# Gated cross-attention and sampled feed-forward layer over 128-row tiles

A Trainium2 kernel in raw Bass, and a series of changes to it. Each change is traced through the code, then its result is given.

The kernel runs as separate instruction streams for the sync, GpSimd, Scalar, Vector and Tensor engines, ordered by `wait_ge` and `then_inc` on named semaphores. A setup phase projects the context to values and keys and folds them with the output and query weights; it walks the list `VISITS`, in which each visit but a `PASS` takes a pair of PSUM banks given by `ROUND = [0, 4, 6, 2]`. Power-of-two scales come from absolute maxima kept in columns of `red`: `part` fills one column, `largest` waits for `PARTS[m]` increments of `parts_ready[m]` and reduces the columns of `parts_of(m)` into `amax`, and `spread` with `power_of_two` turns that into a scale. Afterwards `steps` carries 128-row tiles through scores, a softmax with maxima, attention and the feed-forward products, using high and low halves of each operand.

## The inputs

The reference program's inputs, by name, type and shape:

~~~text
x: float32 [4, 2048, 512]
ctx_768: float32 [4, 77, 384]
g_xattn: float32 [1]
g_ffn: float32 [1]
L0_xattn_Wq: float32 [512, 1024]
L0_xattn_Wk: float32 [384, 1024]
L0_xattn_Wv: float32 [384, 1024]
L0_xattn_Wo: float32 [1024, 512]
L0_xattn_bo: float32 [512]
L0_ffn_W: float32 [8, 512, 512]
L0_ffn_b: float32 [8, 512]
L0_ffn_logits: float32 [8]
L0_ffn_u: float32 [8]
~~~

## The kernel

This version passes the check below. Parts that the changes do not touch are left out, as marked.

~~~python
from contextlib import ExitStack
import concourse.bass as bass
from concourse import mybir
ALU = mybir.AluOpType
ACT = mybir.ActivationFunctionType
AX = mybir.AxisListType
F32 = mybir.dt.float32
F16 = mybir.dt.float16
U32 = mybir.dt.uint32
P = 128
HEADS = 16
DH = 64
EPS = 1e-5
FOLD_BITS = 7
XN_BITS = 8
PROB_BITS = 14
WF_BITS = 12
FLOOR = 1e-15
def flamingo_layer(nc, x, ctx_in, g_xattn, g_ffn, wq, wk, wv, wo, bo, ffn_w, ffn_b, logits, u, out):
    B, SQ, D = x.shape
    _, J, CD = ctx_in.shape
    ID = HEADS * DH
    HJ = HEADS * J
    NOPS = ffn_w.shape[0]
    KT = D // P
    CT = CD // P
    HP = ID // P
    BJ = B * J
    JS = J - 1
    HS = HEADS * JS
    BS = B * JS
    NQ = SQ // P
    NC = -(-HJ // P)
    PW = 2 * J
    CORE = DH
    REST = J - CORE
    MAIN = HEADS * CORE // P
    BODY = (NC - 1) * P
    TAIL = HJ - BODY
    TH = TAIL // 2
    LOW = NC * P
    KEYS = 2 * NC * P
    SIDE = 4 * P
    FOURS = HP // 2
    assert BODY == (MAIN + 1) * P and TAIL % 2 == 0 and TAIL + TH <= P
    HB = 512 // J
    BANKS = [(h, min(h + HB, HEADS)) for h in range(0, HEADS, HB)]
    NT = B * NQ
    RING = 2 * B
    FIRST = 6
    LOOPS = (NT - 2 - FIRST) // RING
    HD = D // 2
    PAIRS = NT // 2 - 1
    PRODUCTS = 7
    assert B == 4 and D == 512 and len(BANKS) == 3 and (NT - 2 - FIRST) % RING == 0
    with ExitStack() as stack:
        def sb(name, shape, dt=F32):
            return stack.enter_context(nc.sbuf_tensor(name, shape, dt))
        def sem(name):
            return stack.enter_context(nc.semaphore(name))
        class Carve:
            def __init__(self, base):
                self.base, self.at = base, 0
            def take(self, words):
                self.at += words
                return self.base[:, self.at - words:self.at]
        A_WORDS = B * HJ
# ... lines 68 to 84 left out
        MAIN_WORDS = B * 2 * MAIN * D // 2
# ... lines 86 to 91 left out
        def at(start, words):
            return work[:, start:start + words]
# ... lines 94 to 133 left out
                   at(D + HP * BJ, 2 * BS).rearrange("p (e n) -> p e n", e=2)]
        assert c.at <= x2T_at and D + HP * BJ + 2 * BS <= RING * D
        free = x2T_at + KT * D
        v_stage = [at(start, 2 * D).rearrange("p (e n) -> p e n", e=2) for start in (x2T_at, free)]
        side_stage = [at(start, B * HEADS * REST).rearrange("p (b n) -> p b n", b=B) for start in (x2T_at + 2 * D, free)]
        assert free + 2 * D <= 16592 - D and 2 * D + B * HEADS * REST <= KT * D
        pick_area = sb("pick_area", [P, 88])
        pick, pick_idx = pick_area[0:1, 0:80], pick_area[0:1, 80:88].bitcast(U32)
        cst = sb("cst", [P, 32])
        stats = sb("stats", [P, 64])
        red = sb("red", [P, 64])
        VV, WO, KK, WQ, WF = range(5)
        FROM = [0, 6, 11, 16, 19]
        PARTS = [5, 4, 4, 2, 1]
        amax, top, pow2, rcp = red[:, 24:29], red[:, 29:34], red[:, 34:39], red[:, 39:44]
        scale_v, scale_q, scale_f, back_o = red[:, 44:45], red[:, 45:46], red[:, 46:47], red[:, 47:48]
        def part_of(m, n):
            return red[:, FROM[m] + n:FROM[m] + n + 1]
        def parts_of(m):
            return red[:, FROM[m]:FROM[m] + PARTS[m] + 1]
        exp_scale, o_scale, f_scale = cst[:, 0:1], cst[:, 1:2], cst[:, 2:3]
        gates, gate_in = cst[:, 4:6], cst[:, 6:8]
        neg_half, eps, neg_one = cst[:, 8:9], cst[:, 9:10], cst[:, 13:14]
        nexp_scale, rcp_bo, bo_scale = cst[:, 10:11], cst[:, 11:12], cst[:, 12:13]
        rsum = cst[:, 16:32]
        bn1, mv1, rstd1, ve1, nm1, nmean1 = stats[:, 0:6], stats[:, 6:8], stats[:, 8:9], stats[:, 9:10], stats[:, 10:11], stats[:, 11:12]
# ... lines 160 to 162 left out
        banks = stack.enter_context(nc.psum_tensor("banks", [P, 8, 512], F32))
        S_BANKS = 4
# ... lines 165 to 213 left out
        def tile(o, m, lag):
            return o + (m + lag) // RING, (m + lag) % RING
        def valid(o):
            return not isinstance(o, int) or 0 <= o < NT // RING
        def nth(o, m, per=1):
            return o * (RING * per) + m * per
        def nth_pair(o, m, per=1):
            return o * (RING // 2 * per) + m // 2 * per
        def number(o, m):
            return o * RING + m if isinstance(o, int) else None
        def is_tile(o, m, *n):
            return number(o, m) in n
        def positive(o, m, back):
            return not isinstance(o, int) or o * RING + m - back >= 0
        def paired(o, m):
            return not isinstance(o, int) or 0 <= o * RING + m < 2 * PAIRS
        def rows_of(o, m):
            return m % B, bass.ds((o * 2 + m // B) * P, P)
        GROUPS = 4
# ... lines 233 to 240 left out
        def operand(i):
            g, j = ((0, 0), (0, 1), (2, 0), (1, 0), (3, 0), (1, 1), (2, 1))[i]
            return group_place(g)[:, :, j]
        def lone_bank(n, half):
            return banks[:, 2 * (n - 2 * PAIRS) + half, 0:HD]
        AS_LOADED, AS_SUMMED = (0, 1, 6), (4, 3, 2, 5)
        def xn_place(o, m):
            return room_b if is_tile(o, m, 0, 1) else xn_late
        def xT_place(o, m):
            return xT_second if is_tile(o, m, 1) else xT
        PIECES = [(0, 2), (2, 3)]
        EARLY = BANKS[1][1] * CORE // P
        def turned_early(o, m):
            return is_tile(o, m, 0, NT - 1)
        def heads_of(piece):
            return BANKS[piece[0]][0], BANKS[piece[1] - 1][1]
        def probs_place(o, m):
            return pT_last if is_tile(o, m, NT - 1) else pT
        def s_bank(m, k):
            h0, h1 = BANKS[k]
            return banks[:, (3 * m + k) % S_BANKS, HB * JS - (h1 - h0) * JS:HB * JS]
# ... lines 262 to 268 left out
            with eng.Fori(0, LOOPS) as o:
                for n in range(RING):
                    step(*tile(o, FIRST, n))
            for n in range(FIRST + LOOPS * RING, NT + 2):
                step(*tile(0, 0, n))
        UNITS = KT * HP
        VALUES = B * FOURS
        ROUND = [0, 4, 6, 2]
        STAGED_VALUES = [3, 6, 9, 12, 14]
        STAGED_KEYS = [3, 7, 11, 15, 19, 23, 30]
        V_GROUPS = [(0, 2), (2, 4), (4, 6), (6, 7), (7, 8)]
        PROJECT, REMAINDER, VALUE, SPREAD, TURN, KEY, PASS = range(7)
        VISITS = [(PROJECT, 0), (PROJECT, 1), (PROJECT, 2), (REMAINDER, 0), (VALUE, 0), (PROJECT, 3), (REMAINDER, 1), (VALUE, 1),
                  (SPREAD, 0), (TURN, 0), (REMAINDER, 2), (VALUE, 2), (REMAINDER, 3), (KEY, 0), (KEY, 1), (VALUE, 3), (TURN, 1),
                  (PASS, 0), (KEY, 2), (KEY, 3), (VALUE, 4), (PASS, 1), (KEY, 4), (KEY, 5), (VALUE, 5), (TURN, 2), (KEY, 6), (KEY, 7), (VALUE, 6),
                  (KEY, 8), (KEY, 9), (VALUE, 7), (TURN, 3), (KEY, 10), (KEY, 11), (VALUE, 8), (KEY, 12), (KEY, 13), (VALUE, 9),
                  (KEY, 14), (KEY, 15)]
        for n in range(10, VALUES):
            VISITS += [(VALUE, n)] + [(KEY, v) for v in (16 + (n - 10) * 8 // 6, 17 + (n - 10) * 8 // 6) if v < 16 + (n - 9) * 8 // 6]
        VISITS += [(KEY, v) for v in range(UNITS - HP, UNITS)]
        assert [n for kind, n in VISITS if kind == KEY] == list(range(UNITS))
        assert sorted(ROUND[VISITS.index((KEY, v)) % len(ROUND)] for v in (UNITS - HP, UNITS - HP + 1)) == [0, 2]
        def place_of(kind, n=0):
            return VISITS.index((kind, n))
        def pair_of(kind, n=0):
            return ROUND[place_of(kind, n) % len(ROUND)]
        def visited_last(place):
            last = place - len(ROUND)
            return visited_last(last) if last >= 0 and VISITS[last][0] == PASS else last
        LAST_FOLDED = (1, 2, 3, 0)
        def key_unit(v):
            return (1 + v % 2, v // 2) if v < 2 * HP else ((v // HP + 1) % KT, v % HP)
        def staged(n):
            return n in STAGED_VALUES
        def staged_before(n):
            return sum(m < n for m in STAGED_VALUES)
        def key_staged(v):
            return v in STAGED_KEYS
        def key_staged_before(v):
            return sum(key_staged(n) for n in range(v))
        def highs_after(n):
            return n + 1 - staged_before(n + 1)
        def key_highs_after(v):
            return v + 1 - key_staged_before(v + 1)
        def pair_banks(first):
            return banks[:, first:first + 2, 0:BS].rearrange("p e (b j) -> p b j e", b=B)
        def pair_of_stage(stage):
            return stage.rearrange("p e (b j) -> p b j e", b=B)
        def place_of_head(n):
            return n // 4 * 4 + n // 2 % 2 + n % 2 * 2
# ... lines 319 to 323 left out
        def value_chunks(n, s):
            return vw[:, n // FOURS, s, 2 * (n % FOURS):2 * (n % FOURS) + 2, :]
        def probs_of(h0, h1):
            first = (h0 * J - BANKS[2][0] * J) % HJ
            return probs[:, first:first + (h1 - h0) * J]
        def by_head(ap):
            return ap.rearrange("p (h n) -> p h n", n=J)
        def by_core(ap):
            return ap.rearrange("p (h n) -> p h n", n=CORE)
        def by_rest(ap):
            return ap.rearrange("p (h n) -> p h n", n=REST)
        def low(lo, value, scale, hi):
            return nc.vector.scalar_tensor_tensor(out=lo, in0=value, scalar=scale, in1=hi, op0=ALU.mult, op1=ALU.subtract)
        @block.sync
        def _(sp):
            for n in range(2):
                half = slice(n * B // 2, (n + 1) * B // 2)
                sp.dma_start(ctx_raw[:, half, :], ctx_in[half, :, :].rearrange("b j n -> j b n")).then_inc(ctx_loaded[n], 16)
            for k in range(CT):
                sp.dma_start(wv_raw[:, k, :], wv[k * P:(k + 1) * P, :]).then_inc(wv_loaded[k], 16)
            sp.dma_start(pick[0:1, 0:NOPS], logits.rearrange("(a n) -> a n", a=1)).then_inc(small_loaded, 16)
            sp.dma_start(pick[0:1, 8:8 + NOPS], u.rearrange("(a n) -> a n", a=1)).then_inc(small_loaded, 16)
# ... lines 346 to 361 left out
            def due(semaphore, count):
                sp.wait_ge(semaphore, count)
                sp.sem_inc(turn_due, 1)
# ... lines 365 to 377 left out
            def turn_group(g, last=False):
                sp.dma_start_transpose(group_place(g).rearrange("p s j k n -> p (s j k) n"),
                                       group_stage(g, last).rearrange("p s n -> p (s n)")).then_inc(last_turned if last else x2T_turned, 16)
# ... lines 381 to 493 left out
        def _(pool):
# ... lines 495 to 571 left out
            def step(o, m):
# ... lines 573 to 581 left out
                if valid(o2) and m % 2 == 1 and paired(o2, m2):
                    pair = nth_pair(o2, m2, GROUPS)
                    left, right = slice(0, HD), slice(HD, D)
                    if positive(o2, m2, 2):
                        pool.wait_ge(x2_lo, pair)
                    nc.gpsimd.tensor_tensor(room_c, room_b[:, left], room_b[:, right], ALU.add).then_inc(x2_summed, 1)
                    pool.wait_ge(x2_summed, pair + 1)
                    nc.gpsimd.tensor_tensor(room_b[:, left], room_a[:, left], room_b[:, left], ALU.subtract).then_inc(x2_summed, 1)
                    pool.wait_ge(x2_summed, pair + 2)
                    pool.wait_ge(x2_lo, pair + 1)
                    nc.gpsimd.tensor_tensor(room_a[:, left], room_c, room_a[:, left], ALU.subtract).then_inc(x2_summed, 1)
                    pool.wait_ge(x2_summed, pair + 3)
                    nc.gpsimd.tensor_tensor(room_a[:, right], room_a[:, right], room_a[:, left], ALU.subtract).then_inc(x2_summed, 1)
                if valid(o2):
                    if is_tile(o2, m2, 0):
# ... lines 597 to 606 left out
        def _(act):
            for b in range(B):
                act.wait_ge(ctxT_done, b + 1)
                nc.scalar.copy(ctxT[:, :, b * J:(b + 1) * J],
                               banks[:, b, 0:CT * J].rearrange("p (k n) -> p k n", k=CT)).then_inc(ctxT_copied, 1)
            act.wait_ge(small_loaded, 32)
            act.wait_ge(pick_step, 2)
            nc.scalar.activation(pick[0:1, 24:32], pick[0:1, 16:24], ACT.Exp, accum_out=pick[0:1, 32:33]).then_inc(pick_step, 1)
            act.wait_ge(pick_step, 3)
            nc.scalar.activation(pick[0:1, 33:34], pick[0:1, 32:33], ACT.Ln).then_inc(pick_step, 1)
# ... lines 617 to 627 left out
            def x_high(o1, m1):
                act.wait_ge(xn_ready, nth(o1, m1) + 1)
                if positive(o1, m1, 1):
                    act.wait_ge(xT_turned, nth(o1, m1, 16))
                nc.scalar.activation(xs[:, 0, :], xn_place(o1, m1), ACT.Copy, scale=2.0 ** XN_BITS).then_inc(x_hi, 1)
            for h0, h1 in V_GROUPS:
                act.wait_ge(v_done, h1)
                nc.scalar.copy(vT[:, h0:h1, :], banks[:, h0:h1, 0:BJ]).then_inc(v_copied, 1)
            def copy_k(n):
                act.wait_ge(k_done, 2 * n + 2)
                nc.scalar.copy(kT[:, 2 * n:2 * n + 2, :],
                               banks[:, pair_of(PROJECT, n):pair_of(PROJECT, n) + 2, 0:BS]).then_inc(k_copied, 1)
            copy_k(0)
            act.wait_ge(scale_v_ready, 1)
            act.wait_ge(v_copied, len(V_GROUPS))
            nc.scalar.activation(vT[:, 5:HP, :], vT[:, 5:HP, :], ACT.Copy, scale=scale_v).then_inc(v_scaled_end, 1)
            def side_copied(t):
                act.wait_ge(side_done, 2 * (t + 1))
                if t == 0:
                    act.wait_ge(parts_ready[WF], 1)
                if t >= 2:
                    act.wait_ge(side_lo, 4 * (t - 1))
                for e in range(2):
                    place = side_stage[t % 2].rearrange("p b (i e m) -> p b i e m", i=FOURS, e=2)[:, :, :, e, :]
                    value = banks[:, pair_of(REMAINDER, t) + e, 0:B * HP * REST].rearrange("p (b i m) -> p b i m", b=B, i=FOURS)
                    nc.scalar.copy(place, value).then_inc(side_staged, 1)
            def value_high(n):
                first = pair_of(VALUE, n)
                act.wait_ge(v_folded, 4 * (n + 1))
                if n >= VALUES - FOURS:
                    act.wait_ge(side_turned, 16 * KT)
                if staged(n):
                    m = staged_before(n)
                    if m == 1:
                        act.wait_ge(side_lo, 4 * KT)
                    if m >= 2:
                        act.wait_ge(v_stage_lo, m - 1)
                    nc.scalar.copy(v_stage[m % 2], banks[:, first:first + 2, :]).then_inc(v_staged, 1)
                else:
                    nc.scalar.copy(value_chunks(n, 0), banks[:, first:first + 2, :]).then_inc(vw_hi, 1)
            def key_high(v):
                k, h = key_unit(v)
                first = pair_of(KEY, v)
                act.wait_ge(a_done, 2 * (v + 1))
                if key_staged(v):
                    n = key_staged_before(v)
                    if n >= 2:
                        act.wait_ge(k_stage_lo, n - 1)
                    nc.scalar.copy(k_stage[n % 2], banks[:, first:first + 2, 0:BS]).then_inc(k_staged, 1)
                else:
                    nc.scalar.copy(pair_of_heads(k, 0, h), pair_banks(first)).then_inc(a_hi, 1)
            def copy_q(n):
                first = pair_of(TURN, n)
                act.wait_ge(wqT_done, 2 * n + 2)
                act.wait_ge(scale_q_ready, 1)
                nc.scalar.activation(wqT[:, 2 * n:2 * n + 2, :], banks[:, first:first + 2, :], ACT.Copy, scale=scale_q).then_inc(wqT_copied[n % 2], 1)
            for kind, n in VISITS:
                if kind == PROJECT and n > 0:
                    copy_k(n)
                if kind == REMAINDER:
                    side_copied(n)
                if kind == VALUE:
                    value_high(n)
                if kind == KEY:
                    key_high(n)
                if kind == TURN and n % 2 == 1:
                    copy_q(n)
                if (kind, n) == (VALUE, 2):
                    x_normalized(0, 0)
                if (kind, n) == (REMAINDER, 3):
                    x_high(0, 0)
            act.wait_ge(exp_scale_ready, 2)
            def exponentials(o, m, k):
# ... lines 701 to 705 left out
                for h in range(h0, h1):
                    place = place_of_head(h)
                    nc.scalar.activation(probs_of(place, place + 1), s_heads(m, k)[:, h - h0, :], ACT.Exp,
                                         bias=nmx[:, h:h + 1], scale=exp_scale, accum_out=sums[:, place:place + 1]).then_inc(exp_done, 1)
            def probs_high(o, m, n):
                h0, h1 = heads_of(PIECES[n])
# ... lines 712 to 724 left out
            def group_high(g, value, last=False):
                nc.scalar.activation(group_stage(g, last)[:, 0, :], value, ACT.Copy, scale=2.0 ** XN_BITS).then_inc(x2_hi, 1)
# ... lines 727 to 748 left out
            def corner_high():
                act.wait_ge(corner_loaded, 16)
                nc.scalar.activation(corner_split[:, 0], corner_raw, ACT.Copy, scale=scale_f).then_inc(corner_hi, 1)
# ... lines 752 to 800 left out
        def _(dve):
# ... lines 802 to 804 left out
            dve.wait_ge(pick_step, 1)
            nc.vector.tensor_scalar(shifted_logits, draw_logits, pick[0:1, 34:35], None, ALU.subtract).then_inc(pick_step, 1)
            dve.wait_ge(pick_step, 6)
            nc.vector.tensor_scalar(pick[0:1, 56:64], shifted_logits, pick[0:1, 33:34], None, ALU.subtract).then_inc(pick_step, 1)
            dve.wait_ge(pick_step, 7)
            nc.vector.tensor_tensor(pick[0:1, 64:72], pick[0:1, 56:64], pick[0:1, 48:56], ALU.subtract).then_inc(pick_step, 1)
            dve.wait_ge(pick_step, 8)
            nc.vector.max(pick[0:1, 72:80], pick[0:1, 64:72]).then_inc(pick_step, 1)
            dve.wait_ge(pick_step, 9)
            nc.vector.max_index(pick_idx[0:1, :], pick[0:1, 72:80], pick[0:1, 64:72]).then_inc(idx_ready, 1)
            def part(m, n, data):
                return nc.vector.tensor_reduce(part_of(m, n), data, AX.XY, ALU.max, apply_absolute_value=True).then_inc(parts_ready[m], 1)
            def largest(m):
                dve.wait_ge(parts_ready[m], PARTS[m])
                nc.vector.reduce_max(amax[:, m:m + 1], parts_of(m), AX.X).then_inc(amax_ready[m], 1)
            def power_of_two(m, bank, at=0):
                dve.wait_ge(amax_spread[m], 1)
                nc.vector.reduce_max(top[:, m:m + 1], banks[:, bank, at:at + P], AX.X).then_inc(pow_step[m], 1)
                dve.wait_ge(pow_step[m], 1)
                nc.vector.tensor_scalar(pow2[:, m:m + 1].bitcast(U32), top[:, m:m + 1].bitcast(U32), 0x7F800000, None,
                                        ALU.bitwise_and).then_inc(pow_step[m], 1)
                dve.wait_ge(pow_step[m], 2)
                nc.vector.reciprocal(rcp[:, m:m + 1], pow2[:, m:m + 1]).then_inc(pow_step[m], 1)
            def x_moments(o1, m1):
                dve.wait_ge(x_loaded[m1], o1 * 16 + 16)
                nc.vector.bn_stats(bn1, xr[:, m1, :]).then_inc(x_stats, 1)
            def x_variance():
                nc.vector.bn_aggr(mv1, bn1).then_inc(x_var, 1)
            def x_low(o1, m1):
                dve.wait_ge(x_hi, nth(o1, m1) + 1)
                low(xs[:, 1, :], xn_place(o1, m1), 2.0 ** XN_BITS, xs[:, 0, :]).then_inc(x_lo, 1)
            def value_part(n):
                dve.wait_ge(v_copied, n + 1)
                part(VV, n, vT[:, V_GROUPS[n][0]:V_GROUPS[n][1], :])
            def key_part(n):
                dve.wait_ge(k_copied, n + 1)
                part(KK, n, kT[:, 2 * n:2 * n + 2, :])
            dve.wait_ge(floor_set, 1)
            for n in range(4):
                dve.wait_ge(wo_loaded[n], 16)
                part(WO, n, wo_raw[:, n * HP // 4:(n + 1) * HP // 4, :])
            largest(WO)
            dve.wait_ge(bo_loaded, 16)
            nc.vector.tensor_reduce(bo_scale, room_b, AX.X, ALU.max, apply_absolute_value=True).then_inc(bo_parts, 1)
            dve.wait_ge(bo_parts, 1)
            nc.vector.tensor_scalar(bo_scale, bo_scale, FLOOR, None, ALU.max).then_inc(bo_parts, 1)
            dve.wait_ge(bo_parts, 2)
            nc.vector.tensor_scalar(bo_scale.bitcast(U32), bo_scale.bitcast(U32), 0x7F800000, None, ALU.bitwise_and).then_inc(bo_parts, 1)
            dve.wait_ge(bo_parts, 3)
            nc.vector.reciprocal(rcp_bo, bo_scale).then_inc(bo_parts, 1)
            value_part(0)
            value_part(1)
            value_part(2)
            power_of_two(WO, 2)
            value_part(3)
            value_part(4)
            largest(VV)
            power_of_two(VV, 3)
            dve.wait_ge(pow_step[WO], 3)
            dve.wait_ge(pow_step[VV], 3)
            nc.vector.scalar_tensor_tensor(out=scale_v, in0=rcp[:, VV:VV + 1], scalar=2.0 ** FOLD_BITS, in1=rcp[:, WO:WO + 1],
                                           op0=ALU.mult, op1=ALU.mult).then_inc(bo_parts, 1)
            dve.wait_ge(bo_parts, 5)
            nc.vector.tensor_scalar(rcp_bo, rcp_bo, 2.0 ** PROB_BITS, scale_v, ALU.mult, ALU.min).then_inc(bo_parts, 1)
            dve.wait_ge(bo_parts, 6)
            nc.vector.tensor_copy(scale_v, rcp_bo).then_inc(scale_v_ready, 1)
            dve.wait_ge(scale_v_ready, 1)
            for h0, h1 in ((0, 1), (1, 2), (2, 5)):
                nc.vector.tensor_scalar(vT[:, h0:h1, :], vT[:, h0:h1, :], scale_v, None, ALU.mult).then_inc(v_scaled, 1)
            def value_low(n):
                if staged(n):
                    return
                first = pair_of(VALUE, n)
                dve.wait_ge(vw_hi, highs_after(n))
                nc.vector.tensor_tensor(value_chunks(n, 1), banks[:, first:first + 2, :], value_chunks(n, 0), ALU.subtract).then_inc(vw_lo, 1)
            def key_low(v):
                if key_staged(v):
# ... lines 882 to 884 left out
                if v in (UNITS - HP, UNITS - HP + 1):
                    first = pair_of(KEY, v)
                    nc.vector.memset(banks[:, first:first + 2, HB * JS:HB * J], 0.0).then_inc(last_zeroed, 1)
                nc.vector.tensor_tensor(pair_of_heads(k, 1, h), pair_banks(pair_of(KEY, v)), pair_of_heads(k, 0, h),
                                        ALU.subtract).then_inc(a_lo, 1)
            def copy_q(n):
                first = pair_of(TURN, n)
                dve.wait_ge(wqT_done, 2 * n + 2)
                dve.wait_ge(scale_q_ready, 1)
                nc.vector.tensor_scalar(wqT[:, 2 * n:2 * n + 2, :], banks[:, first:first + 2, :], scale_q, None, ALU.mult).then_inc(wqT_copied[0], 1)
            def scales():
                back = 2.0 ** -FOLD_BITS
                nc.vector.tensor_scalar(scale_f, rcp[:, WF:WF + 1], 2.0 ** WF_BITS, None, ALU.mult).then_inc(scale_f_ready, 1)
                nc.vector.scalar_tensor_tensor(out=exp_scale, in0=pow2[:, KK:KK + 1], scalar=back * 2.0 ** -XN_BITS * DH ** -0.5,
                                               in1=pow2[:, WQ:WQ + 1], op0=ALU.mult, op1=ALU.mult).then_inc(exp_scale_ready, 1)
                nc.vector.reciprocal(back_o, scale_v).then_inc(o_scale_ready, 1)
                dve.wait_ge(gate_ready, 1)
                nc.vector.scalar_tensor_tensor(out=f_scale, in0=pow2[:, WF:WF + 1], scalar=2.0 ** (-WF_BITS - XN_BITS),
                                               in1=gates[:, 1:2], op0=ALU.mult, op1=ALU.mult).then_inc(f_scale_ready, 1)
                dve.wait_ge(exp_scale_ready, 1)
                nc.vector.tensor_scalar(nexp_scale, exp_scale, -1.0, None, ALU.mult).then_inc(exp_scale_ready, 1)
                dve.wait_ge(o_scale_ready, 1)
                nc.vector.scalar_tensor_tensor(out=o_scale, in0=back_o, scalar=2.0 ** -PROB_BITS, in1=gates[:, 0:1],
                                               op0=ALU.mult, op1=ALU.mult).then_inc(o_scale_ready, 1)
            dve.wait_ge(wf_loaded, 16)
            part(WF, 0, wf_raw)
            largest(WF)
            key_part(0)
            key_part(1)
            nc.vector.tensor_scalar(room_b, room_b, scale_v, None, ALU.mult).then_inc(bo_ready, 1)
            dve.wait_ge(bo_ready, 1)
            nc.vector.tensor_copy(bo_split[0:1, 0, :], room_b[0:1, :]).then_inc(bo_ready, 1)
            dve.wait_ge(bo_ready, 2)
            nc.vector.tensor_tensor(bo_split[0:1, 1, :], room_b[0:1, :], bo_split[0:1, 0, :], ALU.subtract).then_inc(bo_ready, 1)
            for kind, n in VISITS:
                if kind == VALUE:
                    value_low(n)
                if kind == KEY:
                    key_low(n)
                if kind == TURN and n % 2 == 0:
                    copy_q(n)
                if kind == PROJECT and n >= 2:
                    key_part(n)
                if (kind, n) == (PROJECT, 2):
                    for half in range(2):
                        dve.wait_ge(wq_loaded[half], 16)
                        part(WQ, half, wq_raw[:, half * KT // 2:(half + 1) * KT // 2, :])
                    largest(WQ)
                if (kind, n) == (PROJECT, 3):
                    largest(KK)
                if kind == SPREAD:
                    first = pair_of(SPREAD)
                    power_of_two(KK, first)
                    power_of_two(WQ, first + 1)
                    dve.wait_ge(pow_step[KK], 3)
                    dve.wait_ge(pow_step[WQ], 3)
                    nc.vector.scalar_tensor_tensor(out=scale_q, in0=rcp[:, KK:KK + 1], scalar=2.0 ** FOLD_BITS, in1=rcp[:, WQ:WQ + 1],
                                                   op0=ALU.mult, op1=ALU.mult).then_inc(scale_q_ready, 1)
                    power_of_two(WF, first, P)
                if (kind, n) == (PROJECT, 3):
                    x_moments(0, 0)
                    dve.wait_ge(x_stats, 1)
                    x_variance()
                if (kind, n) == (KEY, 1):
                    x_low(0, 0)
                if (kind, n) == (KEY, 12):
                    scales()
                if (kind, n) == (KEY, 24):
                    x_moments(0, 1)
                if (kind, n) == (KEY, 25):
                    dve.wait_ge(x_stats, 2)
                    x_variance()
            NB = len(BANKS)
            def maxima(o, m, k):
                h0, h1 = BANKS[k]
                dve.wait_ge(s_done, nth(o, m, NB) + k + 1)
                nc.vector.reduce_max(mx[:, h0:h1], s_heads(m, k), AX.X).then_inc(mx_ready, 1)
                dve.wait_ge(mx_ready, nth(o, m, NB) + k + 1)
                nc.vector.tensor_scalar(nmx[:, h0:h1], mx[:, h0:h1], nexp_scale, None, ALU.mult).then_inc(nmx_ready, 1)
            def softmax(o, m, n):
                h0, h1 = heads_of(PIECES[n])
# ... lines 966 to 968 left out
                dve.wait_ge(rsum_ready, nth(o, m, 2) + n + 1)
                nc.vector.tensor_tensor(values, values, factors.unsqueeze(2).to_broadcast([P, h1 - h0, J]), ALU.mult).then_inc(p_ready, 1)
            def probs_low(o, m, n):
                h0, h1 = heads_of(PIECES[n])
# ... lines 973 to 979 left out
            def attention_sum(o, m):
# ... lines 981 to 983 left out
                nc.vector.scalar_tensor_tensor(out=xr[:, m, :], in0=o_ps, scalar=o_scale, in1=xr[:, m, :],
                                               op0=ALU.mult, op1=ALU.add).then_inc(x2_ready, 1)
                dve.wait_ge(x2_ready, nth(o, m) + 1)
                nc.vector.bn_stats(bn2, xr[:, m, :]).then_inc(x2_stats, 1)
            def x2_variance(o, m):
                nc.vector.bn_aggr(mv2, bn2).then_inc(x2_var, 1)
            def x2_normalized(o, m):
# ... lines 991 to 993 left out
                elif positive(o, m, 2):
                    dve.wait_ge(x2_lo, nth_pair(o, m, GROUPS) - (1 if m % 2 == 0 else 2))
                nc.vector.tensor_scalar(room_b if m % 2 else room_a, xr[:, m, :], mv2[:, 0:1], rstd2, ALU.subtract, ALU.mult).then_inc(x2n_ready, 1)
            def group_low(g, value, last=False):
                stage = group_stage(g, last)
                low(stage[:, 1, :], value, 2.0 ** XN_BITS, stage[:, 0, :]).then_inc(x2_lo, 1)
# ... lines 1000 to 1006 left out
            def corner_low():
                dve.wait_ge(corner_hi, 1)
                nc.vector.scalar_tensor_tensor(out=corner_split[:, 1], in0=corner_raw, scalar=scale_f, in1=corner_split[:, 0],
                                               op0=ALU.mult, op1=ALU.subtract).then_inc(corner_lo, 1)
            def added(o, m, i):
                part = (chain, side_sum, chain, cross, chain, cross, chain)[i]
# ... lines 1013 to 1130 left out
        @block.tensor
        def _(pe):
            def split_products(ps, lhs, rhs, first, last, onto=False):
                for n, (l, r) in enumerate(((0, 0), (0, 1), (1, 0))):
                    mm = nc.tensor.matmul(ps, lhs(l), rhs(r), start=first and n == 0, stop=last and n == 2, skip_group_check=onto)
                return mm
            def spread(m, bank, at=0):
                pe.wait_ge(amax_ready[m], 1)
                nc.tensor.transpose(banks[:, bank, at:at + P], amax[:, m:m + 1].to_broadcast([P, P]), ident).then_inc(amax_spread[m], 1)
            def keep_running(count, bank=HP - 1):
                for _ in range(count):
                    nc.tensor.transpose(banks[:, bank, 0:P], ident, ident)
            def keep_warm(count, bank=HP - 1):
                folded = a_split[0][:, 0, 0, :]
                for _ in range(count):
                    nc.tensor.matmul(banks[:, bank, :], folded[:, 0:P], folded[:, 0:512], start=True, stop=True)
            pe.wait_ge(ident_ready, 1)
            keep_running(18)
            for b in range(B):
                pe.wait_ge(ctx_loaded[b // (B // 2)], 16)
                for k in range(CT):
                    mm = nc.tensor.transpose(banks[:, b, k * J:(k + 1) * J], ctx_raw[:, b, k * P:(k + 1) * P], ident[0:J, 0:J])
                mm.then_inc(ctxT_done, 1)
            keep_running(8)
            pe.wait_ge(ctxT_copied, B)
            for k in range(CT):
                pe.wait_ge(wv_loaded[k], 16)
                for h in range(HP):
                    mm = nc.tensor.matmul(banks[:, h, 0:BJ], wv_raw[:, k, h * P:(h + 1) * P], ctxT[:, k, :],
                                          start=k == 0, stop=k == CT - 1)
                    if k == CT - 1:
                        mm.then_inc(v_done, 1)
            def keys_of(h):
                if h == 0:
                    pe.wait_ge(ctxT_shifted, B)
                if h % (HP // 2) == 0:
                    pe.wait_ge(wk_loaded[h // (HP // 2)], 16)
                for k in range(CT):
                    mm = nc.tensor.matmul(banks[:, pair_of(PROJECT, h // 2) + h % 2, 0:BS], wk_raw[:, k, h * P:(h + 1) * P], ctxT_from_last[:, k, :],
                                          start=k == 0, stop=k == CT - 1)
                mm.then_inc(k_done, 1)
            def query_turned(n):
                if n == 0:
                    for half in range(2):
                        pe.wait_ge(wq_loaded[half], 16)
                for h in (2 * n, 2 * n + 1):
                    for k in range(KT):
# ... lines 1178 to 1217 left out
            def value_unit(n):
                b, four = n // FOURS, n % FOURS
                first = pair_of(VALUE, n)
                for a in range(2):
                    for e in range(2):
                        rows, h = slice(DH * e, DH * e + DH), 2 * four + a
                        nc.tensor.matmul(banks[CORE * a:CORE * (a + 1), first + e, :], vT[rows, h, b * J:b * J + CORE], wo_raw[rows, h, :],
                                         start=True, stop=True).then_inc(v_folded, 1)
            def key_fold(v):
                k, h = key_unit(v)
                for e in range(2):
                    rows = slice(DH * e, DH * e + DH)
                    nc.tensor.matmul(banks[:, pair_of(KEY, v) + e, 0:BS], wqT[rows, h, k * P:(k + 1) * P], kT[rows, h, :],
                                     start=True, stop=True).then_inc(a_done, 1)
            for place, (kind, n) in enumerate(VISITS):
                if kind == PASS:
                    continue
                if kind == PROJECT and n == 0:
                    pe.wait_ge(v_copied, 2)
                    spread(WO, 2)
                taken_before(place)
                if kind == PROJECT:
                    keys_of(2 * n)
                    keys_of(2 * n + 1)
                if (kind, n) == (PROJECT, 0):
                    spread(VV, 3)
                if (kind, n) == (REMAINDER, 0):
                    pe.wait_ge(v_scaled, 3)
                    pe.wait_ge(v_scaled_end, 1)
                if kind == REMAINDER:
                    remainder(n)
                if kind == VALUE:
                    value_unit(n)
                if kind == SPREAD:
                    spread(WF, pair_of(SPREAD), P)
                    spread(KK, pair_of(SPREAD))
                    spread(WQ, pair_of(SPREAD) + 1)
# ... lines 1255 to 1260 left out
            def bank_folded(n):
                taken = max(v for v in range(UNITS) if pair_of(KEY, v) == n // 2 * 2)
                pe.wait_ge(a_lo, key_highs_after(max(taken, UNITS - HP - 1)))
                pe.wait_ge(k_stage_lo, key_staged_before(UNITS - HP))
                pe.wait_ge(k_staged, key_staged_before(taken + 1))
            def heads_folded(n):
# ... lines 1267 to 1292 left out
            def attention(o, m):
                b, turned, early = m % B, probs_place(o, m), turned_early(o, m)
                turns = 16 if is_tile(o, m, 0) else 32
                if early:
                    pe.wait_ge(pT_parts[0], turns)
                else:
                    pe.wait_ge(pT_turned, nth(o, m, 16) + 16)
                if positive(o, m, 1):
                    pe.wait_ge(x2_ready, nth(o, m))
                else:
                    all_folded()
                    pe.wait_ge(vw_lo, highs_after(VALUES - 1))
                    pe.wait_ge(v_stage_lo, len(STAGED_VALUES))
                    pe.wait_ge(side_turned, 16 * KT)
                    pe.wait_ge(bo_set, 16 * 2 * B)
                def values_of(s, ch):
                    return vw[:, b, s, ch, :] if ch < MAIN else vw_side[:, :, b, 2 * s, :]
                if early:
                    for ch in range(EARLY):
                        for s in range(2):
                            nc.tensor.matmul(o_ps, turned[:, ch, :], values_of(s, ch), start=(ch, s) == (0, 0), stop=False)
                    pe.wait_ge(pT_parts[1], turns)
                    for ch in range(EARLY):
                        nc.tensor.matmul(o_ps, turned[:, NC + ch, :], values_of(0, ch), start=False, stop=False)
                    pe.wait_ge(pT_parts[2], turns)
                    for ch in range(EARLY, NC - 1):
                        for s in range(2):
                            nc.tensor.matmul(o_ps, turned[:, ch, :], values_of(s, ch), start=False, stop=False)
                    pe.wait_ge(pT_turned, nth(o, m, 16) + 16)
                    for ch in range(EARLY, NC - 1):
                        nc.tensor.matmul(o_ps, turned[:, NC + ch, :], values_of(0, ch), start=False, stop=False)
                else:
                    for ch in range(NC - 1):
                        split_products(o_ps, lambda s: turned[:, s * NC + ch, :], lambda s: values_of(s, ch), ch == 0, False)
                rows = TAIL + TH + 1
                for s in range(2):
                    mm = nc.tensor.matmul(o_ps, turned[0:rows, s * NC + NC - 1, :], vw_side[0:rows, :, b, 2 * s + 1, :],
                                          start=False, stop=s == 1)
                mm.then_inc(o_done, 1)
            def product(o, m, i):
                pair = nth_pair(o, m, PRODUCTS)
                place = (chain, side_sum, chain, cross, chain, cross, chain)[i]
                start = i in (0, 1, 3)
                ends = is_tile(o, m, NT - 4)
                if ends and i in (1, 3):
                    pe.wait_ge(f_added, pair - PRODUCTS + 6)
                    pe.wait_ge(x2T_turned, nth_pair(o, m, 16 * GROUPS) + (16 if i == 1 else 32))
                if i == 0:
                    if not positive(o, m, 2):
                        pe.wait_ge(wf_lo, PRODUCTS)
                    else:
                        pe.wait_ge(f_added, pair)
                    pe.wait_ge(x2T_turned, nth_pair(o, m, 16 * GROUPS) + 16)
                if i == 2:
                    pe.wait_ge(x2T_turned, nth_pair(o, m, 16 * GROUPS) + 48)
                if i == 4:
                    if ends:
                        pe.wait_ge(last_turned, 16)
                    else:
                        pe.wait_ge(x2T_turned, nth_pair(o, m, 16 * GROUPS) + 64)
                if i in (2, 4, 5, 6):
                    pe.wait_ge(f_added, pair + {2: 1, 4: 4 if ends else 3, 5: 4, 6: 5}[i])
                x2 = operand(i)
                for k in range(2):
                    mm = split_products(place, lambda s: x2[:, s, k, :], lambda s: wf_split[:, i, s, k, :], start and k == 0, k == 1, i in (2, 4, 5, 6))
                mm.then_inc(f_done, 1)
# ... lines 1359 to 1385 left out
            def step(o, m):
                if is_tile(o, m, NT):
                    last_steps()
                if is_tile(o, m, NT, NT + 1):
                    return
                even = m % 2 == 0
                op, mp = tile(o, m, -1)
                begun = tile(o, m, -4 if even else -5)
                multiplied = valid(begun[0]) and paired(*begun)
                if valid(o):
                    scores(o, m)
                if multiplied:
                    product(*begun, 0 if even else 4)
                    product(*begun, 1 if even else 5)
                if valid(op):
                    if is_tile(op, mp, 1):
                        keep_warm(9)
                    attention(op, mp)
                if multiplied and even:
                    product(*begun, 2)
                    product(*begun, 3)
                if multiplied and not even:
                    product(*begun, 6)
            steps(pe, step)
_INS = ["x", "ctx_768", "g_xattn", "g_ffn", "L0_xattn_Wq", "L0_xattn_Wk", "L0_xattn_Wv", "L0_xattn_Wo", "L0_xattn_bo",
        "L0_ffn_W", "L0_ffn_b", "L0_ffn_logits", "L0_ffn_u"]
def kernel(**inputs):
    import numpy as np
    import concourse.bacc as bacc
# ... lines 1415 to 1418 left out
    for name in _INS:
        a = np.ascontiguousarray(inputs[name])
        arrays[f"in_{name}"] = a
        args.append(nc.dram_tensor(f"in_{name}", a.shape, mb.dt.from_np(a.dtype), kind="ExternalInput").ap())
    shape = inputs["x"].shape
    args.append(nc.dram_tensor("out_0", shape, mb.dt.float32, kind="ExternalOutput").ap())
# ... lines 1425 to 1428 left out
~~~

## The check

Each version is built for the chip and then run in the instruction-level simulator with its race detector on. The run must end, and the outputs must be finite and agree with the reference within bounds. A version can fail by a data race (a PSUM bank conflict among them), a semaphore race, a deadlock, NaN or inf, wrong values, a read of memory that it has not written, or a refusal by the build. The simulator fills memory that was never written with NaN and refuses most reads of bytes that still belong to an earlier tile.

## Change 1, to the kernel above

This one passes the check and is taken as given; a later change starts from it.

~~~diff
--- before.py
+++ after.py
@@ -143,8 +143,8 @@
         stats = sb("stats", [P, 64])
         red = sb("red", [P, 64])
         VV, WO, KK, WQ, WF = range(5)
-        FROM = [0, 6, 11, 16, 19]
-        PARTS = [5, 4, 4, 2, 1]
+        FROM = [0, 6, 11, 16, 20]
+        PARTS = [5, 4, 4, 3, 1]
         amax, top, pow2, rcp = red[:, 24:29], red[:, 29:34], red[:, 34:39], red[:, 39:44]
         scale_v, scale_q, scale_f, back_o = red[:, 44:45], red[:, 45:46], red[:, 46:47], red[:, 47:48]
         def part_of(m, n):
@@ -278,8 +278,8 @@
         STAGED_KEYS = [3, 7, 11, 15, 19, 23, 30]
         V_GROUPS = [(0, 2), (2, 4), (4, 6), (6, 7), (7, 8)]
         PROJECT, REMAINDER, VALUE, SPREAD, TURN, KEY, PASS = range(7)
-        VISITS = [(PROJECT, 0), (PROJECT, 1), (PROJECT, 2), (REMAINDER, 0), (VALUE, 0), (PROJECT, 3), (REMAINDER, 1), (VALUE, 1),
-                  (SPREAD, 0), (TURN, 0), (REMAINDER, 2), (VALUE, 2), (REMAINDER, 3), (KEY, 0), (KEY, 1), (VALUE, 3), (TURN, 1),
+        VISITS = [(PROJECT, 0), (PROJECT, 1), (PROJECT, 2), (PROJECT, 3), (REMAINDER, 0), (SPREAD, 0), (TURN, 0), (VALUE, 0),
+                  (REMAINDER, 1), (KEY, 0), (KEY, 1), (VALUE, 1), (REMAINDER, 2), (TURN, 1), (VALUE, 2), (REMAINDER, 3), (VALUE, 3),
                   (PASS, 0), (KEY, 2), (KEY, 3), (VALUE, 4), (PASS, 1), (KEY, 4), (KEY, 5), (VALUE, 5), (TURN, 2), (KEY, 6), (KEY, 7), (VALUE, 6),
                   (KEY, 8), (KEY, 9), (VALUE, 7), (TURN, 3), (KEY, 10), (KEY, 11), (VALUE, 8), (KEY, 12), (KEY, 13), (VALUE, 9),
                   (KEY, 14), (KEY, 15)]
@@ -637,7 +637,14 @@
                 act.wait_ge(k_done, 2 * n + 2)
                 nc.scalar.copy(kT[:, 2 * n:2 * n + 2, :],
                                banks[:, pair_of(PROJECT, n):pair_of(PROJECT, n) + 2, 0:BS]).then_inc(k_copied, 1)
+            def query_bounds():
+                act.wait_ge(floor_set, 1)
+                act.wait_ge(wq_loaded[0], 16)
+                act.wait_ge(v_done, HP)
+                for k in range(KT // 2):
+                    nc.scalar.activation(wv_raw[:, k, :], wq_raw[:, k, :], ACT.Abs, accum_out=part_of(WQ, 1 + k)).then_inc(parts_ready[WQ], 1)
             copy_k(0)
+            copy_k(1)
             act.wait_ge(scale_v_ready, 1)
             act.wait_ge(v_copied, len(V_GROUPS))
             nc.scalar.activation(vT[:, 5:HP, :], vT[:, 5:HP, :], ACT.Copy, scale=scale_v).then_inc(v_scaled_end, 1)
@@ -682,8 +689,10 @@
                 act.wait_ge(scale_q_ready, 1)
                 nc.scalar.activation(wqT[:, 2 * n:2 * n + 2, :], banks[:, first:first + 2, :], ACT.Copy, scale=scale_q).then_inc(wqT_copied[n % 2], 1)
             for kind, n in VISITS:
-                if kind == PROJECT and n > 0:
+                if kind == PROJECT and n > 1:
                     copy_k(n)
+                if (kind, n) == (PROJECT, 2):
+                    query_bounds()
                 if kind == REMAINDER:
                     side_copied(n)
                 if kind == VALUE:
@@ -859,6 +868,10 @@
             value_part(3)
             value_part(4)
             largest(VV)
+            dve.wait_ge(wf_loaded, 16)
+            part(WF, 0, wf_raw)
+            largest(WF)
+            key_part(0)
             power_of_two(VV, 3)
             dve.wait_ge(pow_step[WO], 3)
             dve.wait_ge(pow_step[VV], 3)
@@ -906,16 +919,13 @@
                 dve.wait_ge(o_scale_ready, 1)
                 nc.vector.scalar_tensor_tensor(out=o_scale, in0=back_o, scalar=2.0 ** -PROB_BITS, in1=gates[:, 0:1],
                                                op0=ALU.mult, op1=ALU.mult).then_inc(o_scale_ready, 1)
-            dve.wait_ge(wf_loaded, 16)
-            part(WF, 0, wf_raw)
-            largest(WF)
-            key_part(0)
             key_part(1)
-            nc.vector.tensor_scalar(room_b, room_b, scale_v, None, ALU.mult).then_inc(bo_ready, 1)
-            dve.wait_ge(bo_ready, 1)
-            nc.vector.tensor_copy(bo_split[0:1, 0, :], room_b[0:1, :]).then_inc(bo_ready, 1)
-            dve.wait_ge(bo_ready, 2)
-            nc.vector.tensor_tensor(bo_split[0:1, 1, :], room_b[0:1, :], bo_split[0:1, 0, :], ALU.subtract).then_inc(bo_ready, 1)
+            def bias_split():
+                nc.vector.tensor_scalar(room_b, room_b, scale_v, None, ALU.mult).then_inc(bo_ready, 1)
+                dve.wait_ge(bo_ready, 1)
+                nc.vector.tensor_copy(bo_split[0:1, 0, :], room_b[0:1, :]).then_inc(bo_ready, 1)
+                dve.wait_ge(bo_ready, 2)
+                nc.vector.tensor_tensor(bo_split[0:1, 1, :], room_b[0:1, :], bo_split[0:1, 0, :], ALU.subtract).then_inc(bo_ready, 1)
             for kind, n in VISITS:
                 if kind == VALUE:
                     value_low(n)
@@ -926,9 +936,8 @@
                 if kind == PROJECT and n >= 2:
                     key_part(n)
                 if (kind, n) == (PROJECT, 2):
-                    for half in range(2):
-                        dve.wait_ge(wq_loaded[half], 16)
-                        part(WQ, half, wq_raw[:, half * KT // 2:(half + 1) * KT // 2, :])
+                    dve.wait_ge(wq_loaded[1], 16)
+                    part(WQ, 0, wq_raw[:, KT // 2:KT, :])
                     largest(WQ)
                 if (kind, n) == (PROJECT, 3):
                     largest(KK)
@@ -941,11 +950,12 @@
                     nc.vector.scalar_tensor_tensor(out=scale_q, in0=rcp[:, KK:KK + 1], scalar=2.0 ** FOLD_BITS, in1=rcp[:, WQ:WQ + 1],
                                                    op0=ALU.mult, op1=ALU.mult).then_inc(scale_q_ready, 1)
                     power_of_two(WF, first, P)
-                if (kind, n) == (PROJECT, 3):
+                if (kind, n) == (VALUE, 0):
+                    bias_split()
                     x_moments(0, 0)
                     dve.wait_ge(x_stats, 1)
                     x_variance()
-                if (kind, n) == (KEY, 1):
+                if (kind, n) == (VALUE, 3):
                     x_low(0, 0)
                 if (kind, n) == (KEY, 12):
                     scales()
@@ -1398,8 +1408,6 @@
                     product(*begun, 0 if even else 4)
                     product(*begun, 1 if even else 5)
                 if valid(op):
-                    if is_tile(op, mp, 1):
-                        keep_warm(9)
                     attention(op, mp)
                 if multiplied and even:
                     product(*begun, 2)
~~~

## Change 2, to the kernel above

~~~diff
--- before.py
+++ after.py
@@ -637,7 +637,14 @@
                 act.wait_ge(k_done, 2 * n + 2)
                 nc.scalar.copy(kT[:, 2 * n:2 * n + 2, :],
                                banks[:, pair_of(PROJECT, n):pair_of(PROJECT, n) + 2, 0:BS]).then_inc(k_copied, 1)
+            def query_bounds():
+                act.wait_ge(floor_set, 1)
+                act.wait_ge(wq_loaded[0], 16)
+                act.wait_ge(v_done, HP)
+                for k in range(KT // 2):
+                    nc.scalar.activation(wv_raw[:, k, :], wq_raw[:, k, :], ACT.Abs, accum_out=part_of(WQ, 1 + k)).then_inc(parts_ready[WQ], 1)
             copy_k(0)
+            copy_k(1)
             act.wait_ge(scale_v_ready, 1)
             act.wait_ge(v_copied, len(V_GROUPS))
             nc.scalar.activation(vT[:, 5:HP, :], vT[:, 5:HP, :], ACT.Copy, scale=scale_v).then_inc(v_scaled_end, 1)
@@ -682,8 +689,10 @@
                 act.wait_ge(scale_q_ready, 1)
                 nc.scalar.activation(wqT[:, 2 * n:2 * n + 2, :], banks[:, first:first + 2, :], ACT.Copy, scale=scale_q).then_inc(wqT_copied[n % 2], 1)
             for kind, n in VISITS:
-                if kind == PROJECT and n > 0:
+                if kind == PROJECT and n > 1:
                     copy_k(n)
+                if (kind, n) == (PROJECT, 2):
+                    query_bounds()
                 if kind == REMAINDER:
                     side_copied(n)
                 if kind == VALUE:
@@ -1140,10 +1149,6 @@
             def keep_running(count, bank=HP - 1):
                 for _ in range(count):
                     nc.tensor.transpose(banks[:, bank, 0:P], ident, ident)
-            def keep_warm(count, bank=HP - 1):
-                folded = a_split[0][:, 0, 0, :]
-                for _ in range(count):
-                    nc.tensor.matmul(banks[:, bank, :], folded[:, 0:P], folded[:, 0:512], start=True, stop=True)
             pe.wait_ge(ident_ready, 1)
             keep_running(18)
             for b in range(B):
@@ -1398,8 +1403,6 @@
                     product(*begun, 0 if even else 4)
                     product(*begun, 1 if even else 5)
                 if valid(op):
-                    if is_tile(op, mp, 1):
-                        keep_warm(9)
                     attention(op, mp)
                 if multiplied and even:
                     product(*begun, 2)
~~~

The change adds query_bounds on ScalarE, which writes Abs sums into the WQ parts, moves copy_k(1) ahead of the scale_v_ready wait, and removes keep_warm. Two things are to be checked: whether copy_k(1) can finish without any engine waiting in a circle on scale_v_ready, and whether each part_of(WQ, n) column has one writer and parts_ready[WQ] at PARTS[WQ] covers all writes.

`copy_k(1)` waits for `k_done` at 4, which `keys_of(2)` and `keys_of(3)` raise at (PROJECT, 1), place 1 of `VISITS`. The tensor engine's `pe.wait_ge(v_scaled, 3)` stands at (REMAINDER, 0), place 3. VectorE builds `scale_v` from `v_copied` and two spreads, and waits on `k_copied` in `key_part`, behind that. These waits form no circle.

With `FROM[WQ]` = 16, `accum_out=part_of(WQ, 1 + k)` writes columns 17 and 18 of `red`. VectorE's loop over `half` still writes columns 16 and 17, so column 17 has two writers. At (PROJECT, 2) `key_part(2)` takes `k_copied` at 3, which orders VectorE behind `copy_k(2)`. ScalarE issues `query_bounds` after that copy, and `dve.wait_ge(wq_loaded[1], 16)` covers only a load. The two writes of column 17 are unordered; if the Abs sum lands last, the maximum of half 1 is lost.

`parts_ready[WQ]` also collects four increments against `PARTS[WQ]` = 2, but VectorE issues its write of column 17 before that wait in `largest(WQ)`.

Verdict: it fails with a data race.

Result: the version failed with a data race.

~~~text
RaceCondition: Single-core race (core 0)
WRITE(red) without proper synchronization with prior op WRITE(red) which is Activation instruction #19, but this WRITE is only synchronized with Activation instructions through #18.
Prior Instruction I-1242 : ACT Activation wait:S[v_done]>=8 out=[dt.float32@fold_area_set+4928:[[19712, 128], [1, 1024]], dt.float32@red_set+17:[[64, 128], [1, 1]]] in=[dt.float32@fold_area_set+14784:[[19712, 128], [1, 1024]], 0, 1, 0] func=ActivationFunctionType.Abs  update:S[parts_ready3]++1
Current Instruction I-2352 : DVE TensorReduce wait:S[wq_loaded1]>=16 out=[dt.float32@red_set+17:[[64, 128], [1, 1]]] in=[dt.float32@fold_area_set+16832:[[19712, 128], [1024, 2], [1, 1024]]] op=AluOpType.max axis=AxisListType.XY apply_absolute_value=True  update:S[parts_ready3]++1
~~~

## Change 3, on top of change 1

~~~diff
--- before.py
+++ after.py
@@ -143,8 +143,8 @@
         stats = sb("stats", [P, 64])
         red = sb("red", [P, 64])
         VV, WO, KK, WQ, WF = range(5)
-        FROM = [0, 6, 11, 16, 20]
-        PARTS = [5, 4, 4, 3, 1]
+        FROM = [0, 6, 11, 16, 19]
+        PARTS = [5, 4, 4, 2, 1]
         amax, top, pow2, rcp = red[:, 24:29], red[:, 29:34], red[:, 34:39], red[:, 39:44]
         scale_v, scale_q, scale_f, back_o = red[:, 44:45], red[:, 45:46], red[:, 46:47], red[:, 47:48]
         def part_of(m, n):
@@ -1249,7 +1249,7 @@
                 if kind == PROJECT:
                     keys_of(2 * n)
                     keys_of(2 * n + 1)
-                if (kind, n) == (PROJECT, 0):
+                if (kind, n) == (PROJECT, 1):
                     spread(VV, 3)
                 if (kind, n) == (REMAINDER, 0):
                     pe.wait_ge(v_scaled, 3)
@@ -1408,6 +1408,8 @@
                     product(*begun, 0 if even else 4)
                     product(*begun, 1 if even else 5)
                 if valid(op):
+                    if is_tile(op, mp, 1):
+                        keep_warm(9)
                     attention(op, mp)
                 if multiplied and even:
                     product(*begun, 2)
~~~

The change sets FROM and PARTS to two WQ parts with WF at column 19, moves spread(VV, 3) after the second key projection, and restores keep_warm(9). Two things are to be checked: whether parts_ready[WQ] at PARTS[WQ] means that every column largest(WQ) reads is final, and whether bank 3 is read by power_of_two(VV, 3) before (PROJECT, 3) writes it.

Three instructions raise `parts_ready[WQ]`: VectorE's `part(WQ, 0, wq_raw[:, KT // 2:KT, :])`, which fills column 16 of `red`, and the two activations of `query_bounds`, which fill columns 17 and 18. With `PARTS[WQ]` = 2, `parts_of(WQ)` spans columns 16 to 18, while `largest(WQ)` waits for two of the three increments. At (PROJECT, 2) `k_copied` at 3 orders VectorE behind `copy_k(2)` only, and `query_bounds` follows that copy.

The count of 2 can come from both activations, with column 16 unfinished; the Trainium skill, "VectorE: DVE Perf Modes", states that a same-engine read after a write needs a semaphore. It can also come from the first activation and VectorE, with column 18 unfinished. Either set meets the wait, so it does not say which columns are final.

`ROUND[3]` = 2 puts `keys_of(7)` into bank 3, issued after `spread(VV, 3)` on the tensor engine. `power_of_two(VV, 3)` precedes VectorE's loop over `VISITS`; the miscounted wait does not depend on bank 3.

Verdict: it fails with a semaphore race.

Result: the version failed with a semaphore race.

~~~text
SemaphoreRace: DVE (I-2347) waits for semaphore $134 parts_ready3 >= 2, which can be met by Activation (I-1242) (incremented it to 1), Activation (I-1243) (incremented it to 2) and also by Activation (I-1242) (incremented it to 1), DVE (I-2345) (incremented it to 3): on hardware the wait may pass after either.
~~~

## Change 4, to the kernel above

~~~diff
--- before.py
+++ after.py
@@ -859,6 +859,10 @@
             value_part(3)
             value_part(4)
             largest(VV)
+            dve.wait_ge(wf_loaded, 16)
+            part(WF, 0, wf_raw)
+            largest(WF)
+            key_part(0)
             power_of_two(VV, 3)
             dve.wait_ge(pow_step[WO], 3)
             dve.wait_ge(pow_step[VV], 3)
@@ -1140,10 +1144,6 @@
             def keep_running(count, bank=HP - 1):
                 for _ in range(count):
                     nc.tensor.transpose(banks[:, bank, 0:P], ident, ident)
-            def keep_warm(count, bank=HP - 1):
-                folded = a_split[0][:, 0, 0, :]
-                for _ in range(count):
-                    nc.tensor.matmul(banks[:, bank, :], folded[:, 0:P], folded[:, 0:512], start=True, stop=True)
             pe.wait_ge(ident_ready, 1)
             keep_running(18)
             for b in range(B):
@@ -1398,8 +1398,6 @@
                     product(*begun, 0 if even else 4)
                     product(*begun, 1 if even else 5)
                 if valid(op):
-                    if is_tile(op, mp, 1):
-                        keep_warm(9)
                     attention(op, mp)
                 if multiplied and even:
                     product(*begun, 2)
~~~

The change adds a WF part, largest(WF) and key_part(0) on VectorE before power_of_two(VV, 3), leaves the later copies in place, and removes keep_warm. Two things are to be checked: whether parts_ready[KK] at PARTS[KK] means all four key parts have landed when largest(KK) reads them, and whether amax_ready[WF] and parts_ready[WF] at 1 mean that amax and wf_raw are finished with.

`key_part(0)` is now issued twice, so `parts_ready[KK]` gets five increments against `PARTS[KK]` = 4: two for part 0 and one each for parts 1, 2 and 3. At (PROJECT, 3) `largest(KK)` can pass on the first four while `key_part(3)` is still writing column 14 of `red`. This place does not hold, but it lies inside the loop over `VISITS`.

The WF place comes earlier on VectorE. The first `part(WF, 0, wf_raw)` raises `parts_ready[WF]` to 1, and the first `largest(WF)` waits for it. The later copy, ahead of the loop, writes column 19 again, and its `largest(WF)` waits for 1 once more, a count already standing. It reads columns 19 and 20 with no wait ordering it behind the second write. The Trainium skill, "VectorE: DVE Perf Modes", states that consecutive operations on this engine can read stale data without a semaphore. Write and read of column 19 race, and this is met first.

`amax_ready[WF]` at 1 likewise stands before the second `largest(WF)` rewrites `amax`, so that count alone does not order `spread(WF, ...)` behind the rewrite.

Verdict: it fails with a data race.

Result: the version failed with a data race.

~~~text
RaceCondition: Single-core race (core 0)
READ(red) without proper synchronization with prior op WRITE(red) which is DVE instruction #37, but this READ is only synchronized with DVE instructions through #33.
Prior Instruction I-2336 : DVE TensorReduce wait:S[wf_loaded]>=16 out=[dt.float32@red_set+19:[[64, 128], [1, 1]]] in=[dt.float32@work_set+13008:[[16592, 128], [512, 4], [1, 512]]] op=AluOpType.max axis=AxisListType.XY apply_absolute_value=True  update:S[parts_ready4]++1
Current Instruction I-2338 : DVE TensorReduce wait:S[parts_ready4]>=1 out=[dt.float32@red_set+28:[[64, 128], [1, 1]]] in=[dt.float32@red_set+19:[[64, 128], [1, 2]]] op=AluOpType.max axis=AxisListType.X  update:S[amax_ready4]++1
~~~
